# A change to a kernel

A Trainium2 kernel in Tile for eight cores. Each change is traced through the code before it is run; then its result is given, and at the end why.

## The inputs

From the reference program:

~~~python
kernel_name = 'mk_macaron_d1_jaxref_r8_c641a3'
~~~

The reference program's inputs, by name, type and shape, before any split over the cores:

~~~text
L0_attn_x: bfloat16 [4, 1024, 128]
L0_attn_gamma: bfloat16 [128]
L0_attn_w_q: bfloat16 [128, 1024]
L0_attn_w_kv: bfloat16 [128, 2048]
L0_attn_null_kv: bfloat16 [16, 4, 64]
L0_attn_q_scale: bfloat16 [64]
L0_attn_k_scale: bfloat16 [64]
L0_attn_w_out: bfloat16 [1024, 128]
L0_ffn_Wc: bfloat16 [128, 32, 4]
L0_ffn_bc: bfloat16 [32, 4]
L0_ffn_W1: bfloat16 [32, 4, 128, 32]
L0_ffn_b1: bfloat16 [32, 4, 32]
L0_ffn_W2: bfloat16 [32, 4, 128, 32]
L0_ffn_b2: bfloat16 [32, 4, 128]
~~~

## The kernel

This version passes the check below.

~~~python
import math
import ml_dtypes
import numpy as np
import concourse.bass as bass
from concourse import mybir
from concourse.libnrt import PhysicalAddress
from concourse.kernels.custom_comms.operand import DstId, remote_transfer
from concourse.kernels.custom_comms.subchip_allgather import NODE, plan
from concourse.masks import make_identity
A = mybir.AluOpType
F = mybir.ActivationFunctionType
AX = mybir.AxisListType
BF = mybir.dt.bfloat16
FP = mybir.dt.float32
NPBF = ml_dtypes.bfloat16
HEADS, DH, N, D = 16, 64, 1024, 128
SLOTS, PAIRS = 8, 4
KR = DH + 6
EPS = 1e-5
NEG = -30000.0
GROUPS = [list(range(8))]
def input_shard_spec():
    return {
        "L0_attn_x": (("core_a", "core_b"), "hbm", None),
        "L0_ffn_W1": (("core_a", "core_b", "hbm"), None, None, None),
        "L0_ffn_W2": (("core_a", "core_b", "hbm"), None, None, None),
    }
def _slopes():
    start = 2.0 ** (-(2.0 ** (-(math.log2(HEADS) - 3.0))))
    return np.array([start * start**i for i in range(HEADS)], dtype=np.float32).astype(np.float64)
def _split3(v):
    hi = v.astype(NPBF)
    r = v - hi.astype(np.float64)
    mid = r.astype(NPBF)
    lo = (r - mid.astype(np.float64)).astype(NPBF)
    return np.stack([hi, mid, lo], axis=-1)
AUG = PAIRS * 8 * 2 * 2 * 6
C_MASK, C_M16, C_SEL, C_NUL, C_END = AUG, AUG + 128, AUG + 144, AUG + 272, AUG + 278
def _tables():
    sl = _slopes()
    tab = np.zeros((2, 128, C_END), NPBF)
    p = np.arange(128)
    for h in range(2):
        aug = np.ones((128, PAIRS, 8, 2, 2, 6), NPBF)
        for s in range(SLOTS):
            for u in range(8):
                pos = _split3(sl[2 * s + h] * (128.0 * u + p))
                aug[:, s // 2, u, 0, s % 2, 3:6] = pos
                aug[:, s // 2, u, 1, s % 2, 0:3] = -pos
        tab[h, :, :AUG] = aug.reshape(128, AUG)
        tab[h, :, C_MASK:C_M16] = np.where(p[:, None] > p[None, :], NEG, 0.0).astype(NPBF)
        row = np.arange(128)
        tab[h, :, C_M16:C_SEL] = ((row[:, None] // 2) % 16 == np.arange(16)[None]).astype(NPBF)
        for k in range(2):
            for s in range(SLOTS):
                r = k * 8 + s
                tab[h, r, C_SEL:C_NUL] = ((row // 32 == s // 2) & (row // 16 % 2 == s % 2) & (row % 2 == k)).astype(NPBF)
                tab[h, r, C_NUL : C_NUL + 3] = 1.0
                tab[h, r, C_NUL + 3 : C_END] = _split3(np.array(sl[2 * s + h] * (k - 2.0)))
    tie = np.tile((np.arange(32, dtype=np.float32) * np.float32(1e-6 / 31.0))[None], (128, 1))
    oh = np.zeros((32, 32, 64), NPBF)
    oh[np.arange(32), np.arange(32)] = 1.0
    return tab, tie, oh.reshape(32, 2048), np.zeros((64, SLOTS * N), NPBF)
def _pair_exchange(tc, nc, name, out, sends):
    with tc.collective(replica_groups=GROUPS, shared_outs=[out], sems=1, stream=name) as cc:
        (sem,) = cc.sems
        for arm in tc.SwitchCoreId([mybir.EngineType.Pool], n=NODE):
            me = plan(2, arm.node_id_4 & 1)[arm.pa.phys]
            tr = []
            for par, w in enumerate(me.writes):
                pa = PhysicalAddress.from_phys(w.dst)
                src, dst = sends(me.rank, par)
                tr.append(
                    remote_transfer(
                        dst_ids=[DstId(rid=pa.rid, pnc=pa.pnc)],
                        dma_engine_mask=w.engines,
                        remote_sem=sem.sem,
                        src=src,
                        dst=dst,
                    )
                )
            cc.remote_dma_fused(tr)
        cc.wait_inc(sem, 16, acquire=[out])
def kernel(tc, ins, outs):
    nc = tc.nc
    tab_np, tie_np, oh_np, zer_np = _tables()
    tab_dr = nc.inline_tensor(tab_np, name="const_tab")
    tie_dr = nc.inline_tensor(tie_np, name="tie_tab")
    oh_dr = nc.inline_tensor(oh_np, name="oh_tab")
    zer_dr = nc.inline_tensor(zer_np, name="zer_tab")
    pid = nc.partition_id()
    half = pid % 2
    with (
        tc.sbuf_pool(name="cst", bufs=1) as cst,
        tc.sbuf_pool(name="wrk", bufs=1) as wrk,
        tc.sbuf_pool(name="rot", bufs=2) as rot,
    ):
        x0 = cst.tile([128, 4, 128], BF, name="x0")
        w1l = cst.tile([128, 512], BF, name="w1l")
        w2l = cst.tile([128, 512], BF, name="w2l")
        nc.sync.dma_start(out=x0[:], in_=ins["L0_attn_x"][0].rearrange("(t p) d -> p t d", p=128))
        nc.scalar.dma_start(
            out=w2l[:].rearrange("p (e f) -> p e f", f=32), in_=ins["L0_ffn_W2"].rearrange("e s d f -> d (e s) f")
        )
        nc.sync.dma_start(
            out=w1l[:].rearrange("p (e f) -> p e f", f=32), in_=ins["L0_ffn_W1"].rearrange("e s d f -> d (e s) f")
        )
        nc.scalar.preload_act_table_set("natural_log_exp_and_others")
        with tc.manual_schedule(engines={mybir.EngineType.Pool}):
            ident = cst.tile([128, 128], BF, name="ident")
            make_identity(nc, ident[:])
            wc = cst.tile([128, 128], BF, name="wc")
            nc.sync.dma_start(out=wc[:], in_=ins["L0_ffn_Wc"].rearrange("d e s -> d (e s)"))
            bcb = cst.tile([128, 1], BF, name="bcb")
            nc.sync.dma_start(out=bcb[:], in_=ins["L0_ffn_bc"].rearrange("e (s o) -> (e s) o", o=1))
            tie = cst.tile([128, 32], FP, name="tie")
            nc.sync.dma_start(out=tie[:], in_=tie_dr[:])
            b1 = cst.tile([32, 128], BF, name="b1")
            nc.sync.dma_start(out=b1[:], in_=ins["L0_ffn_b1"].rearrange("e s f -> e (s f)"))
            onehot = cst.tile([32, 2048], BF, name="onehot")
            nc.sync.dma_start(out=onehot[:], in_=oh_dr[:])
            b2 = cst.tile([128, 128], BF, name="b2")
            nc.sync.dma_start(out=b2[:], in_=ins["L0_ffn_b2"].rearrange("e s d -> (e s) d"))
            epst = cst.tile([128, 2], FP, name="epst")
            nc.vector.memset(epst[:, 0:1], EPS)
            nc.vector.memset(epst[:, 1:2], EPS * EPS)
            hb = cst.tile([128, 32, 4, 16], BF, name="hb")
            nc.vector.memset(hb[:], 0.0)
            KA = cst.tile([128, SLOTS, N], BF, name="KA")
            QA = cst.tile([128, SLOTS, N], BF, name="QA")
            w1 = cst.tile([128, 8, 512], BF, name="w1")
            w2 = cst.tile([128, 8, 512], BF, name="w2")
            w2t = cst.tile([128, 512], BF, name="w2t")
            with tc.psum_pool(name="psw", bufs=1) as psw:
                pw = psw.tile([128, 4, 128], BF, name="pw")
                for e in range(4):
                    nc.tensor.transpose(pw[:, e, :], w2l[:, e * 128 : (e + 1) * 128], ident[:])
                nc.scalar.copy(w2t[:], pw[:].rearrange("p e d -> p (e d)"))
            with tc.collective(replica_groups=GROUPS, shared_outs=[w1[:], w2[:]], sems=2, stream="w") as cc:
                s1, s2 = cc.sems
                n1 = cc.remote_dma_broadcast_einops(w1[:], w1l[:], remote_sem=s1, repeat="R p f -> S p R f")
                n2 = cc.remote_dma_broadcast_einops(w2[:], w2t[:], remote_sem=s2, repeat="R p f -> S p R f")
                cc.wait_inc(s1, n1, acquire=[w1[:]])
                cc.wait_inc(s2, n2, acquire=[w2[:]])
        w1f = w1[:].rearrange("p r f -> p (r f)")
        w2f = w2[:].rearrange("p r f -> p (r f)")
        def head_cols(ap2):
            return ap2.rearrange("c (s t d) -> c s t d", t=2, d=DH)[:, :, bass.ds(half, 1), :].rearrange("c s o d -> c s (o d)")
        wkq = cst.tile([128, 2, 512], BF, name="wkq")
        wv = cst.tile([128, 512], BF, name="wv")
        for t, src in (
            (wkq[:, 0], ins["L0_attn_w_kv"][:, 0:1024]),
            (wkq[:, 1], ins["L0_attn_w_q"][:, :]),
            (wv[:], ins["L0_attn_w_kv"][:, 1024:2048]),
        ):
            nc.sync.dma_start(out=t.rearrange("c (s d) -> c s d", d=DH), in_=head_cols(src))
        gam = cst.tile([128, 1], BF, name="gam")
        nc.sync.dma_start(out=gam[:], in_=ins["L0_attn_gamma"].rearrange("(d o) -> d o", o=1))
        tab = cst.tile([128, C_END], BF, name="tab")
        nc.sync.dma_start(out=tab[:], in_=tab_dr[bass.ds(half, 1)].rearrange("o p c -> (o p) c"))
        qs = cst.tile([64, 2], BF, name="qs")
        nc.sync.dma_start(out=qs[:, 0:1], in_=ins["L0_attn_q_scale"].rearrange("(d o) -> d o", o=1))
        nc.sync.dma_start(out=qs[:, 1:2], in_=ins["L0_attn_k_scale"].rearrange("(d o) -> d o", o=1))
        nkv = cst.tile([16, 2, DH], BF, name="nkv")
        nv = ins["L0_attn_null_kv"].rearrange("(s t) (k c) d -> k t s (c d)", t=2, c=2)
        for k in range(2):
            nc.sync.dma_start(
                out=nkv[8 * k : 8 * k + 8].rearrange("s c d -> s (c d)"),
                in_=nv[k, bass.ds(half, 1)].rearrange("o s f -> (o s) f"),
            )
        wo = cst.tile([128, PAIRS, 128], BF, name="wo")
        wov = ins["L0_attn_w_out"].rearrange("(p l t d) m -> l t d p m", l=2, t=2, d=DH)
        for l in range(2):
            nc.sync.dma_start(
                out=wo[64 * l : 64 * l + 64],
                in_=wov[l, bass.ds(half, 1)].rearrange("o d p m -> (o d) p m"),
            )
        for t in (KA, QA):
            nc.sync.dma_start(out=t[64:128].rearrange("p s n -> p (s n)"), in_=zer_dr[:])
        def consts():
            nc.gpsimd.memset(NK[:], 0.0)
            nc.gpsimd.memset(pn[:], 0.0)
            nc.gpsimd.tensor_copy(
                KQB[:, :, :, DH:KR], tab[:, 0:AUG].rearrange("p (a b) -> p a b", b=6).rearrange("p (q a) b -> p q a b", q=PAIRS)
            )
            nc.gpsimd.memset(vaug[:, :, :, DH : DH + 1], 1.0)
            nc.gpsimd.memset(c8[:], 1.0)
            qsf = cst.tile([64, 2], FP, name="qsf")
            nc.gpsimd.tensor_copy(qsf[:], qs[:])
            nc.gpsimd.tensor_tensor(c8[0:64], qsf[:, 0:1], qsf[:, 1:2], op=A.mult)
            nc.gpsimd.tensor_scalar(c8[0:64], c8[0:64], 8.0, None, op0=A.mult)
            nsq = cst.tile([16, DH], FP, name="nsq")
            nc.gpsimd.tensor_tensor(nsq[:], nkv[:, 0], nkv[:, 0], op=A.mult)
            nss = cst.tile([16, 1], FP, name="nss")
            nc.vector.tensor_reduce(nss[:], nsq[:], axis=AX.X, op=A.add)
            nc.vector.tensor_scalar_max(nss[:], nss[:], 1e-24)
            nc.scalar.activation(nss[:], nss[:], F.Ln)
            nc.scalar.activation(nss[:], nss[:], F.Exp, scale=-0.5)
            ntok = cst.tile([16, KR], BF, name="ntok")
            nc.vector.tensor_scalar(ntok[:, 0:DH], nkv[:, 0], nss[:, 0:1], None, op0=A.mult)
            nc.vector.tensor_copy(ntok[:, DH:KR], tab[0:16, C_NUL:C_END])
            nvb = cst.tile([16, DH + 1], BF, name="nvb")
            nc.gpsimd.memset(nvb[:], 1.0)
            nc.gpsimd.tensor_copy(nvb[:, 0:DH], nkv[:, 1])
            bk = bankP([128, 16], BF)
            nc.tensor.transpose(bk[0:KR, :], ntok[:], ident[0:16, 0:16])
            nc.vector.tensor_copy(NK[0:KR, :], bk[0:KR, :])
            bk = bankP([128, DH + 1])
            nc.tensor.matmul(bk[:], lhsT=tab[0:16, C_SEL:C_NUL], rhs=nvb[:], start=True, stop=True)
            vb = cst.tile([128, DH + 1], BF, name="vb")
            nc.vector.tensor_copy(vb[:], bk[:])
            nc.gpsimd.tensor_tensor(
                VN[:].rearrange("r l t d -> r (l t) d"),
                vb[:].unsqueeze(1).broadcast_to((128, 16, DH + 1)),
                tab[:, C_M16:C_SEL].unsqueeze(2).broadcast_to((128, 16, DH + 1)),
                op=A.mult,
            )
        KQB = cst.tile([128, PAIRS, 32, KR], BF, name="KQB")
        vaug = cst.tile([128, 8, SLOTS, DH + 1], BF, name="vaug")
        NK = cst.tile([128, 16], BF, name="NK")
        VN = cst.tile([128, 2, 8, DH + 1], BF, name="VN")
        pn = cst.tile([128, PAIRS, 128], BF, name="pn")
        PNT = cst.tile([128, PAIRS, 128], BF, name="PNT")
        c8 = cst.tile([128, 1], FP, name="c8")
        gamf = cst.tile([128, 1], FP, name="gamf")
        bcf = cst.tile([128, 1], FP, name="bcf")
        nc.vector.tensor_copy(bcf[:], bcb[:])
        def ffn_banks(ps):
            return [
                lambda shape, dt=FP, tag=tag, n=n: ps.tile(shape, dt, tag=tag, name="b" + tag, bufs=n)
                for tag, n in (("A", 4), ("O", 2), ("P", 2))
            ]
        bankA = bankO = bankP = None
        def layernorm(x, name, twice):
            st = wrk.tile([128, 4, nc.vector.BN_STATS_DIM], FP, name=name + "st")
            mv = wrk.tile([128, 4, 2], FP, name=name + "mv")
            for t in range(4):
                nc.vector.bn_stats(st[:, t, :], x[:, t, :])
                nc.vector.bn_aggr(mv[:, t, :], st[:, t, :])
            r = wrk.tile([128, 4], FP, name=name + "r")
            if twice:
                nc.scalar.activation(r[:], mv[:, :, 1], F.Ln, scale=1.0 + EPS, bias=epst[:, 1:2])
            else:
                nc.scalar.activation(r[:], mv[:, :, 1], F.Ln, bias=epst[:, 0:1])
            nc.scalar.activation(r[:], r[:], F.Exp, scale=-0.5)
            xh = wrk.tile([128, 4, 128], BF, name=name + "xh")
            for t in range(4):
                nc.vector.tensor_scalar(
                    xh[:, t, :], x[:, t, :], mv[:, t, 0:1], r[:, t : t + 1], op0=A.subtract, op1=A.mult
                )
            return xh
        def transpose4(src, bank):
            for t in range(4):
                nc.tensor.transpose(bank[:, t, :], src[:, t, :], ident[:])
        def ffn(x, out, name):
            xh = layernorm(x, name, False)
            pt = bankA([128, 4, 128], BF)
            transpose4(xh, pt)
            xT = wrk.tile([128, 512], BF, name=name + "xT")
            nc.scalar.copy(xT[:], pt[:].rearrange("p t c -> p (t c)"))
            pl = bankA([128, 512])
            nc.tensor.matmul(pl[:], lhsT=wc[:], rhs=xT[:], start=True, stop=True)
            lt = wrk.tile([128, 16, 32], FP, name=name + "lt")
            nc.vector.scalar_tensor_tensor(
                lt[:],
                pl[:].rearrange("p (n t) -> p n t", t=32),
                bcf[:, 0:1],
                tie[:].unsqueeze(1).broadcast_to((128, 16, 32)),
                op0=A.add,
                op1=A.add,
            )
            mx = wrk.tile([128, 16], FP, name=name + "mx")
            nc.vector.tensor_reduce(mx[:], lt[:], axis=AX.X, op=A.max)
            pmT = wrk.tile([128, 4, 128], BF, name=name + "pmT")
            nc.vector.tensor_tensor(
                pmT[:].rearrange("p a (g t) -> p (a g) t", t=32),
                lt[:],
                mx[:].unsqueeze(2).broadcast_to((128, 16, 32)),
                op=A.is_equal,
            )
            pp = bankA([128, 4, 128], BF)
            transpose4(pmT, pp)
            pm = wrk.tile([128, 4, 128], BF, name=name + "pm")
            nc.scalar.copy(pm[:], pp[:])
            pt2 = wrk.tile([128, 128, 16], BF, name=name + "pt2")
            for g in range(4):
                bk = (bankO if g % 2 == 0 else bankP)([128, 4, 128])
                for t in range(4):
                    nc.tensor.matmul(
                        bk[:, t, :],
                        lhsT=xh[32 * g : 32 * g + 32, t, :],
                        rhs=pm[32 * g : 32 * g + 32, t, :],
                        start=True,
                        stop=True,
                        tile_position=(32 * g, 0),
                    )
                eng = nc.vector.tensor_copy if g % 2 == 0 else nc.scalar.copy
                eng(pt2[:, :, 4 * g : 4 * g + 4].rearrange("d e t -> d t e"), bk[:])
            rps = wrk.tile([128, 16, 128], BF, name=name + "rps")
            for q in range(4):
                bk = bankA([128, 8, 4, 16])
                nc.tensor.matmul(
                    bk[:].rearrange("p e s n -> p (e s n)"),
                    lhsT=b1[:],
                    rhs=onehot[:, q * 512 : (q + 1) * 512],
                    start=True,
                    stop=False,
                    skip_group_check=True,
                )
                for e in range(8):
                    ee = 8 * q + e
                    nc.tensor.matmul(
                        bk[:, e].rearrange("p s n -> p (s n)"),
                        lhsT=w1f[:, ee * 128 : (ee + 1) * 128],
                        rhs=pt2[:, 4 * ee : 4 * ee + 4, :].rearrange("p s n -> p (s n)"),
                        start=False,
                        stop=(e == 7),
                        skip_group_check=True,
                    )
                for s in range(4):
                    o = hb[32 * s : 32 * s + 32, 8 * q : 8 * q + 8, s, :]
                    i = bk[32 * s : 32 * s + 32, :, s, :]
                    if s % 2 == 0:
                        nc.vector.tensor_scalar_max(o, i, 0.0)
                    else:
                        nc.scalar.activation(o, i, F.Relu)
                b2k = (bankO if q % 2 == 0 else bankP)([128, 8, 4, 16])
                for e in range(8):
                    ee = 8 * q + e
                    nc.tensor.matmul(
                        b2k[:, e].rearrange("p s n -> p (s n)"),
                        lhsT=w2f[:, ee * 128 : (ee + 1) * 128],
                        rhs=hb[:, ee].rearrange("p s n -> p (s n)"),
                        start=True,
                        stop=True,
                    )
                eng = nc.vector.tensor_copy if q % 2 == 0 else nc.scalar.copy
                eng(
                    rps[:, :, 32 * q : 32 * q + 32].rearrange("d n e -> d e n"),
                    b2k[:].rearrange("p e s n -> p (e s) n"),
                )
            rts = wrk.tile([128, 16, 128], BF, name=name + "rts")
            for h in range(4):
                bk = bankA([128, 4, 128], BF)
                for j in range(4):
                    nc.tensor.transpose(bk[:, j, :], rps[:, 4 * h + j, :], ident[:])
                eng = nc.vector.tensor_copy if h % 2 == 0 else nc.scalar.copy
                eng(rts[:, 4 * h : 4 * h + 4, :], bk[:])
            res = bankP([128, 4, 128])
            for t in range(4):
                nc.tensor.matmul(
                    res[:, t, :], lhsT=pmT[:, t, :], rhs=b2[:], start=(t == 0), stop=False, skip_group_check=True
                )
            for g in range(4):
                for t in range(4):
                    nc.tensor.matmul(
                        res[32 * g : 32 * g + 32, t, :],
                        lhsT=pmT[:, t, 32 * g : 32 * g + 32],
                        rhs=rts[:, 4 * g + t, :],
                        start=False,
                        stop=True,
                        tile_position=(0, 32 * g),
                        skip_group_check=True,
                    )
            nc.vector.scalar_tensor_tensor(out[:], res[:], 0.5, x[:], op0=A.mult, op1=A.add)
        x1 = wrk.tile([128, 4, 128], FP, name="x1")
        with tc.psum_pool(name="psf1", bufs=1) as ps:
            bankA, bankO, bankP = ffn_banks(ps)
            with tc.manual_schedule(engines={mybir.EngineType.Pool}):
                consts()
            ffn(x0, x1, "f1")
            nc.vector.tensor_copy(gamf[:], gam[:])
            xn = layernorm(x1, "at", True)
            pt = bankA([128, 4, 128], BF)
            transpose4(xn, pt)
            xTo = wrk.tile([128, 512], BF, name="xTo")
            nc.vector.tensor_scalar(xTo[:], pt[:].rearrange("p t c -> p (t c)"), gamf[:, 0:1], None, op0=A.mult)
            XT = wrk.tile([128, 2, 512], BF, name="XT")
            _pair_exchange(tc, nc, "x1", XT[:], lambda me, dst: (xTo[:], XT[:, me, :]))
            XTf = XT[:].rearrange("p h c -> p (h c)")
        OT = wrk.tile([128, PAIRS, N], BF, name="OT")
        rl = wrk.tile([128, PAIRS, 2, 2, 4], FP, name="rl")
        part = wrk.tile([128, 2, 4, 128], BF, name="part")
        with tc.psum_pool(name="psa", bufs=1) as ps:
            def bankS():
                return ps.tile([128, 2, 512], FP, tag="S", name="bS", bufs=2)
            def bankO(shape, dt=FP):
                return ps.tile(shape, dt, tag="O", name="bO", bufs=2)
            def bankP(shape, dt=FP):
                return ps.tile(shape, dt, tag="P", name="bP", bufs=2)
            def prep_v(u):
                bk = bankO([128, 512]) if u < 4 else bankP([128, 512])
                nc.tensor.matmul(bk[:], lhsT=XTf[:, u * 128 : (u + 1) * 128], rhs=wv[:], start=True, stop=True)
                eng = nc.scalar.copy if u < 4 else nc.vector.tensor_copy
                eng(vaug[:, u, :, 0:DH], bk[:].rearrange("p (s d) -> p s d", d=DH))
            def prep_a(p, uu, early=False):
                bk = bankP([128, 8, DH])
                for i in range(2):
                    u = 2 * uu + i
                    nc.tensor.matmul(
                        bk[:, 4 * i : 4 * i + 4, :].rearrange("p a d -> p (a d)"),
                        lhsT=XTf[:, u * 128 : (u + 1) * 128],
                        rhs=wkq[:, :, p * 128 : (p + 1) * 128],
                        start=True,
                        stop=True,
                    )
                sq = rot.tile([128, 8, DH], FP, name="sq")
                nc.scalar.activation(sq[:], bk[:], F.Square)
                ss = rot.tile([128, 8], FP, name="ss")
                nc.vector.tensor_reduce(ss[:], sq[:], axis=AX.X, op=A.add)
                nc.vector.tensor_scalar_max(ss[:], ss[:], 1e-24)
                rr = rot.tile([128, 8], FP, name="rr")
                nc.scalar.activation(rr[:], ss[:], F.Ln)
                nc.scalar.activation(rr[:], rr[:], F.Exp, scale=-0.5)
                nc.vector.tensor_tensor(
                    KQB[:, p, 8 * uu : 8 * uu + 8, 0:DH], bk[:], rr[:].unsqueeze(2).broadcast_to((128, 8, DH)), op=A.mult
                )
            def prep_b(p, uu, early=False):
                bk = bankP([128, 2, 2, 2, 128], BF)
                for kq in range(2):
                    for l in range(2):
                        for i in range(2):
                            nc.tensor.transpose(
                                bk[0:KR, kq, l, i, :], KQB[:, p, 8 * uu + 4 * i + 2 * kq + l, :], ident[:]
                            )
                c = slice(uu * 256, uu * 256 + 256)
                nc.vector.tensor_copy(
                    KA[0:KR, 2 * p : 2 * p + 2, c], bk[0:KR, 0].rearrange("r l i c -> r l (i c)")
                )
                nc.vector.tensor_scalar(
                    QA[0:KR, 2 * p : 2 * p + 2, c],
                    bk[0:KR, 1].rearrange("r l i c -> r l (i c)"),
                    c8[0:KR, 0:1],
                    None,
                    op0=A.mult,
                )
            def null_keys(p, qb):
                bk = bankP([128, 2, 4, 2])
                for l in range(2):
                    s = 2 * p + l
                    for t in range(4):
                        c = qb * 512 + t * 128
                        nc.tensor.matmul(
                            bk[:, l, t, :], lhsT=QA[:, s, c : c + 128], rhs=NK[:, s :: 8], start=True, stop=True
                        )
                nc.scalar.activation(
                    pn[:, p, 32 * p : 32 * p + 32].rearrange("q (l t k) -> q l t k", l=2, k=2)[:, :, 4 * qb : 4 * qb + 4, :],
                    bk[:],
                    F.Exp,
                )
                bt = bankP([128, 128], BF)
                nc.tensor.transpose(bt[:], pn[:, p, :], ident[:])
                nc.vector.tensor_copy(PNT[:, p, :], bt[:])
            steps = [(p, qb, u) for p in range(PAIRS) for qb in range(2) for u in range(4 * qb + 3, -1, -1)]
            live = {}
            def emit_s(i):
                p, qb, u = steps[i]
                q0 = qb * 512
                c0 = max(0, 128 * u - q0)
                w = 512 - c0
                diag = 128 * u >= q0
                S = bankS()
                for l in range(2):
                    s = 2 * p + l
                    m = diag and p == 0
                    nc.tensor.matmul(
                        S[:, l, 0:w],
                        lhsT=KA[:, s, u * 128 : (u + 1) * 128],
                        rhs=QA[:, s, q0 + c0 : q0 + 512],
                        start=True,
                        stop=not m,
                        skip_group_check=True,
                    )
                    if m:
                        nc.tensor.matmul(
                            S[:, l, 0:128],
                            lhsT=ident[:],
                            rhs=tab[:, C_MASK:C_M16],
                            start=False,
                            stop=True,
                            skip_group_check=True,
                        )
                P = rot.tile([128, 2, 512], BF, name="P", bufs=4)
                nc.scalar.activation(P[:, :, 0:w], S[:, :, 0:w], F.Exp)
                if diag and p > 0:
                    nc.gpsimd.affine_select(
                        P[:, :, 0:128],
                        P[:, :, 0:128],
                        pattern=[[0, 2], [1, 128]],
                        compare_op=A.is_ge,
                        fill=0.0,
                        base=0,
                        channel_multiplier=-1,
                    )
                live[i] = (P, c0)
            def emit_pv(i):
                p, qb, u = steps[i]
                P, c0 = live.pop(i)
                if u == 4 * qb + 3:
                    O = [bankO([128, 4, DH + 1]) for _ in range(2)]
                    live["O"] = O
                    for l in range(2):
                        nc.tensor.matmul(
                            O[l][:].rearrange("q t d -> q (t d)"),
                            lhsT=PNT[:, p, :],
                            rhs=VN[:, l, 4 * qb : 4 * qb + 4, :].rearrange("r t d -> r (t d)"),
                            start=True,
                            stop=False,
                            skip_group_check=True,
                        )
                O = live["O"]
                for l in range(2):
                    for t in range(c0 // 128, 4):
                        nc.tensor.matmul(
                            O[l][:, t, :],
                            lhsT=P[:, l, t * 128 - c0 : t * 128 - c0 + 128],
                            rhs=vaug[:, u, 2 * p + l, :],
                            start=False,
                            stop=(u == 0),
                            skip_group_check=True,
                        )
            def normalise(p, qb):
                O = live["O"]
                On = rot.tile([128, 4, 2, DH], BF, name="On")
                for l in range(2):
                    nc.vector.reciprocal(rl[:, p, qb, l], O[l][:, :, DH])
                    nc.vector.tensor_tensor(
                        On[:, :, l, :],
                        O[l][:, :, 0:DH],
                        rl[:, p, qb, l].unsqueeze(2).broadcast_to((128, 4, DH)),
                        op=A.mult,
                    )
                return On
            def to_ot(p, qb, On):
                bk = bankP([128, 4, 128], BF)
                for t in range(4):
                    nc.tensor.transpose(bk[:, t, :], On[:, t].rearrange("p l d -> p (l d)"), ident[:])
                nc.vector.tensor_copy(OT[:, p, qb * 512 : qb * 512 + 512], bk[:].rearrange("p t c -> p (t c)"))
            extra = {}
            def at(i, f, *a):
                extra.setdefault(i, []).append((f, a))
            base = {}
            for i, (p, qb, u) in enumerate(steps):
                base.setdefault((p, qb), i)
            at(0, prep_a, 0, 2)
            at(0, prep_a, 0, 3)
            at(1, prep_b, 0, 2)
            at(1, prep_b, 0, 3)
            for u in range(4, 8):
                at(u - 4, prep_v, u)
            at(3, null_keys, 0, 1)
            for p in range(PAIRS):
                b = base[(p, 1)]
                if p + 1 < PAIRS:
                    f = base[(p, 0)]
                    span = [f + 1, f + 3, f + 5, f + 7] if p else [f + 3, f + 5, f + 6, f + 7]
                    for uu in range(4):
                        at(span[uu], prep_a, p + 1, uu)
                        at(span[uu] + 2, prep_b, p + 1, uu)
                    at(base[(p + 1, 0)] - 2, null_keys, p + 1, 0)
                    at(base[(p + 1, 1)] - 2, null_keys, p + 1, 1)
            with tc.manual_schedule(engines={mybir.EngineType.PE, mybir.EngineType.Activation, mybir.EngineType.DVE, mybir.EngineType.Pool}):
                for u in range(2):
                    prep_a(0, u, True)
                for u in range(2):
                    prep_b(0, u, True)
                for u in range(4):
                    prep_v(u)
                null_keys(0, 0)
                emit_s(0)
                emit_s(1)
                pend = []
                for i, (p, qb, u) in enumerate(steps):
                    emit_pv(i)
                    if u == 0:
                        pend.append((i, p, qb, normalise(p, qb)))
                    if i + 2 < len(steps):
                        emit_s(i + 2)
                    for f, a in extra.get(i, []):
                        f(*a)
                    if pend and pend[0][0] < i:
                        to_ot(*pend.pop(0)[1:])
                for e in pend:
                    to_ot(*e[1:])
            for qb in range(2):
                bk = bankP([128, 4, 128])
                for t in range(4):
                    for p in range(PAIRS):
                        c = qb * 512 + t * 128
                        nc.tensor.matmul(
                            bk[:, t, :], lhsT=OT[:, p, c : c + 128], rhs=wo[:, p, :], start=(p == 0), stop=(p == PAIRS - 1)
                        )
                nc.vector.tensor_copy(part[:, qb], bk[:])
        rec = wrk.tile([128, 2, 4, 128], BF, name="rec")
        _pair_exchange(
            tc,
            nc,
            "x2",
            rec[:],
            lambda me, dst: (part[:, dst].rearrange("p t d -> p (t d)"), rec[:, me].rearrange("p t d -> p (t d)")),
        )
        x2 = wrk.tile([128, 4, 128], FP, name="x2")
        nc.vector.tensor_tensor(x2[:], rec[:, 0], rec[:, 1], op=A.add)
        nc.vector.tensor_tensor(x2[:], x2[:], x1[:], op=A.add)
        x3 = wrk.tile([128, 4, 128], BF, name="x3")
        with tc.psum_pool(name="psf2", bufs=1) as ps:
            bankA, bankO, bankP = ffn_banks(ps)
            ffn(x2, x3, "f2")
        every = wrk.tile([128, 8, 512], BF, name="every")
        with tc.collective(replica_groups=GROUPS, shared_outs=[every[:]], sems=1, stream="o") as cc:
            (so,) = cc.sems
            n = cc.remote_dma_broadcast_einops(
                every[:], x3[:].rearrange("p t d -> p (t d)"), remote_sem=so, repeat="R p f -> S p R f"
            )
            cc.wait_inc(so, n, acquire=[every[:]])
        for b in range(4):
            for h in range(2):
                eng = nc.sync if h == 0 else nc.scalar
                eng.dma_start(
                    out=outs[0][b, h * 512 : (h + 1) * 512].rearrange("(t p) d -> p t d", p=128),
                    in_=every[:, 2 * b + h].rearrange("p (t d) -> p t d", d=128),
                )
~~~

## The check

Each version is built for the chip and then run in the instruction-level simulator with its race detector on. The run must end, and the outputs must be finite and agree with the reference within bounds. A version can fail by a data race, a semaphore race, a deadlock, NaN or inf, wrong values, a read of memory that it has not written, or a refusal by the build. The simulator fills memory that was never written with NaN and refuses most reads of bytes that still belong to an earlier tile. Tile gives a tile its slot at its first write; tiles of one tag take their slots in the order in which the code first writes them, while other ready work may be reordered; a deadlock over slots is found when the kernel is built.

## Change 1, to the kernel above

~~~diff
--- before.py
+++ after.py
@@ -185,6 +185,7 @@
             )
             nc.gpsimd.memset(vaug[:, :, :, DH : DH + 1], 1.0)
             nc.gpsimd.memset(c8[:], 1.0)
+            nc.gpsimd.memset(mhalf[:], -0.5)
             qsf = cst.tile([64, 2], FP, name="qsf")
             nc.gpsimd.tensor_copy(qsf[:], qs[:])
             nc.gpsimd.tensor_tensor(c8[0:64], qsf[:, 0:1], qsf[:, 1:2], op=A.mult)
@@ -222,6 +223,7 @@
         pn = cst.tile([128, PAIRS, 128], BF, name="pn")
         PNT = cst.tile([128, PAIRS, 128], BF, name="PNT")
         c8 = cst.tile([128, 1], FP, name="c8")
+        mhalf = cst.tile([128, 8], FP, name="mhalf")
         gamf = cst.tile([128, 1], FP, name="gamf")
         bcf = cst.tile([128, 1], FP, name="bcf")
         nc.vector.tensor_copy(bcf[:], bcb[:])
@@ -388,13 +390,11 @@
                 return ps.tile(shape, dt, tag="O", name="bO", bufs=2)
             def bankP(shape, dt=FP):
                 return ps.tile(shape, dt, tag="P", name="bP", bufs=2)
-            def prep_v(u):
-                bk = bankO([128, 512]) if u < 4 else bankP([128, 512])
+            def prep_v(u, bk, eng):
                 nc.tensor.matmul(bk[:], lhsT=XTf[:, u * 128 : (u + 1) * 128], rhs=wv[:], start=True, stop=True)
-                eng = nc.scalar.copy if u < 4 else nc.vector.tensor_copy
                 eng(vaug[:, u, :, 0:DH], bk[:].rearrange("p (s d) -> p s d", d=DH))
-            def prep_a(p, uu, early=False):
-                bk = bankP([128, 8, DH])
+            unit = {}
+            def proj(p, uu, bk):
                 for i in range(2):
                     u = 2 * uu + i
                     nc.tensor.matmul(
@@ -404,19 +404,30 @@
                         start=True,
                         stop=True,
                     )
-                sq = rot.tile([128, 8, DH], FP, name="sq")
-                nc.scalar.activation(sq[:], bk[:], F.Square)
-                ss = rot.tile([128, 8], FP, name="ss")
+            def unit_a(p, uu):
+                bk = bankP([128, 8, DH])
+                proj(p, uu, bk)
+                raw = rot.tile([128, 8, DH], FP, name="raw", bufs=3)
+                nc.gpsimd.tensor_copy(raw[:], bk[:])
+                sq = rot.tile([128, 8, DH], FP, name="sq", bufs=3)
+                nc.gpsimd.tensor_tensor(sq[:], raw[:], raw[:], op=A.mult)
+                unit[p, uu] = (raw, sq)
+            def unit_norm(p, uu):
+                raw, sq = unit[p, uu]
+                ss = rot.tile([128, 8], FP, name="ss", bufs=4)
                 nc.vector.tensor_reduce(ss[:], sq[:], axis=AX.X, op=A.add)
                 nc.vector.tensor_scalar_max(ss[:], ss[:], 1e-24)
-                rr = rot.tile([128, 8], FP, name="rr")
-                nc.scalar.activation(rr[:], ss[:], F.Ln)
-                nc.scalar.activation(rr[:], rr[:], F.Exp, scale=-0.5)
+                rr = rot.tile([128, 8], FP, name="rr", bufs=4)
+                nc.gpsimd.tensor_tensor(rr[:], ss[:], mhalf[:], op=A.pow)
+                unit[p, uu] = (raw, rr)
+            def unit_scale(p, uu):
+                raw, rr = unit.pop((p, uu))
                 nc.vector.tensor_tensor(
-                    KQB[:, p, 8 * uu : 8 * uu + 8, 0:DH], bk[:], rr[:].unsqueeze(2).broadcast_to((128, 8, DH)), op=A.mult
-                )
-            def prep_b(p, uu, early=False):
-                bk = bankP([128, 2, 2, 2, 128], BF)
+                    KQB[:, p, 8 * uu : 8 * uu + 8, 0:DH], raw[:], rr[:].unsqueeze(2).broadcast_to((128, 8, DH)), op=A.mult
+                )
+            def unit_b(p, uu, bk=None):
+                if bk is None:
+                    bk = bankP([128, 2, 2, 2, 128], BF)
                 for kq in range(2):
                     for l in range(2):
                         for i in range(2):
@@ -434,7 +445,7 @@
                     None,
                     op0=A.mult,
                 )
-            def null_keys(p, qb):
+            def null_a(p, qb):
                 bk = bankP([128, 2, 4, 2])
                 for l in range(2):
                     s = 2 * p + l
@@ -448,6 +459,7 @@
                     bk[:],
                     F.Exp,
                 )
+            def null_b(p, qb):
                 bt = bankP([128, 128], BF)
                 nc.tensor.transpose(bt[:], pn[:, p, :], ident[:])
                 nc.vector.tensor_copy(PNT[:, p, :], bt[:])
@@ -539,49 +551,87 @@
             extra = {}
             def at(i, f, *a):
                 extra.setdefault(i, []).append((f, a))
-            base = {}
-            for i, (p, qb, u) in enumerate(steps):
-                base.setdefault((p, qb), i)
-            at(0, prep_a, 0, 2)
-            at(0, prep_a, 0, 3)
-            at(1, prep_b, 0, 2)
-            at(1, prep_b, 0, 3)
+            def start():
+                bx = bankS()
+                banks = [bankP([128, 8, DH]), bankP([128, 8, DH])]
+                banks += [bx[:, h].rearrange("p (a d) -> p a d", d=DH) for h in range(2)]
+                sqs, rrs = [], []
+                for uu in range(4):
+                    proj(0, uu, banks[uu])
+                    if uu < 2:
+                        prep_v(uu, bankO([128, 512]), nc.scalar.copy)
+                    sq = rot.tile([128, 8, DH], FP, name="sq", bufs=3)
+                    nc.scalar.activation(sq[:], banks[uu][:], F.Square)
+                    sqs.append(sq)
+                by = ps.tile([128, 2, 1024], BF, tag="S", name="bS", bufs=2)
+                for uu in range(4):
+                    ss = rot.tile([128, 8], FP, name="ss", bufs=4)
+                    nc.vector.tensor_reduce(ss[:], sqs[uu][:], axis=AX.X, op=A.add)
+                    nc.vector.tensor_scalar_max(ss[:], ss[:], 1e-24)
+                    rr = rot.tile([128, 8], FP, name="rr", bufs=4)
+                    nc.gpsimd.tensor_tensor(rr[:], ss[:], mhalf[:], op=A.pow)
+                    rrs.append(rr)
+                    def scale(v):
+                        nc.vector.tensor_tensor(
+                            KQB[:, 0, 8 * v : 8 * v + 8, 0:DH],
+                            banks[v][:],
+                            rrs[v][:].unsqueeze(2).broadcast_to((128, 8, DH)),
+                            op=A.mult,
+                        )
+                    if uu == 1:
+                        for v in range(2):
+                            scale(v)
+                        for v in range(2):
+                            unit_b(0, v, by[:, v].rearrange("p (a b c d) -> p a b c d", a=2, b=2, c=2))
+                        for v in range(2, 4):
+                            prep_v(v, bankO([128, 512]), nc.scalar.copy)
+                        null_a(0, 0)
+                        emit_s(0)
+                        null_b(0, 0)
+                for v in range(2, 4):
+                    scale(v)
+                for v in range(2, 4):
+                    unit_b(0, v)
+                emit_s(1)
             for u in range(4, 8):
-                at(u - 4, prep_v, u)
-            at(3, null_keys, 0, 1)
-            for p in range(PAIRS):
-                b = base[(p, 1)]
-                if p + 1 < PAIRS:
-                    f = base[(p, 0)]
-                    span = [f + 1, f + 3, f + 5, f + 7] if p else [f + 3, f + 5, f + 6, f + 7]
-                    for uu in range(4):
-                        at(span[uu], prep_a, p + 1, uu)
-                        at(span[uu] + 2, prep_b, p + 1, uu)
-                    at(base[(p + 1, 0)] - 2, null_keys, p + 1, 0)
-                    at(base[(p + 1, 1)] - 2, null_keys, p + 1, 1)
-            with tc.manual_schedule(engines={mybir.EngineType.PE, mybir.EngineType.Activation, mybir.EngineType.DVE, mybir.EngineType.Pool}):
-                for u in range(2):
-                    prep_a(0, u, True)
-                for u in range(2):
-                    prep_b(0, u, True)
-                for u in range(4):
-                    prep_v(u)
-                null_keys(0, 0)
-                emit_s(0)
-                emit_s(1)
+                at(u - 4, lambda u: prep_v(u, bankP([128, 512]), nc.vector.tensor_copy), u)
+            at(1, null_a, 0, 1)
+            at(2, null_b, 0, 1)
+            for p in range(1, PAIRS):
+                b = 12 * (p - 1)
+                for uu in range(4):
+                    k = b + 3 * uu
+                    at(k, unit_a, p, uu)
+                    at(k + 2, unit_norm, p, uu)
+                    at(k + 3, unit_scale, p, uu)
+                    at(k + 4, unit_b, p, uu)
+                at(b + 10, null_a, p, 0)
+                at(b + 11, null_b, p, 0)
+                at(b + 14, null_a, p, 1)
+                at(b + 15, null_b, p, 1)
+            with tc.manual_schedule(
+                engines={
+                    mybir.EngineType.PE,
+                    mybir.EngineType.Activation,
+                    mybir.EngineType.DVE,
+                    mybir.EngineType.Pool,
+                }
+            ):
+                start()
                 pend = []
-                for i, (p, qb, u) in enumerate(steps):
-                    emit_pv(i)
-                    if u == 0:
-                        pend.append((i, p, qb, normalise(p, qb)))
-                    if i + 2 < len(steps):
+                n = len(steps)
+                for i in range(n + 2):
+                    if i + 2 < n:
                         emit_s(i + 2)
                     for f, a in extra.get(i, []):
                         f(*a)
-                    if pend and pend[0][0] < i:
-                        to_ot(*pend.pop(0)[1:])
-                for e in pend:
-                    to_ot(*e[1:])
+                    if pend:
+                        to_ot(*pend.pop(0))
+                    if 1 <= i <= n:
+                        emit_pv(i - 1)
+                        p, qb, u = steps[i - 1]
+                        if u == 0:
+                            pend.append((p, qb, normalise(p, qb)))
             for qb in range(2):
                 bk = bankP([128, 4, 128])
                 for t in range(4):
~~~

### Trace

**Step 1. The diff, hunk by hunk.**
- `consts()`: a Pool memset of `mhalf` to -0.5.
- Declarations: `mhalf`, `[128, 8]` FP, SBUF pool `cst`.
- `prep_v`: now takes a bank and a copy function. `prep_a` splits into `proj`, `unit_a`, `unit_norm` and `unit_scale`, with `raw` and `sq` (bufs 3), `ss` and `rr` (bufs 4), PSUM tag P, and a dict `unit`.
- `prep_b` becomes `unit_b`, with an optional bank.
- `null_keys` splits into `null_a` and `null_b`.
- The opening becomes `start()`, which borrows two tag-S tiles, `bx` and `by`. The `at(...)` table is renumbered, and the main loop runs `range(n + 2)` with `emit_pv(i - 1)`.

**Step 2. `mhalf`.** Is it written under that name before its first read? `consts()` runs inside the `psf1` block, after the line `mhalf = cst.tile([128, 8], FP, name="mhalf")`. All 8 columns of 128 partitions get -0.5. The first reader is `nc.gpsimd.tensor_tensor(rr[:], ss[:], mhalf[:], op=A.pow)` in `start()`, later in the code and also on Pool. Tile tracks the dependency. `rr`, `ss` and `mhalf` are all SBUF, FP, `[128, 8]`. Whether Pool implements `pow` is not settled by the printed lines, and the Trainium skill does not say. This point stays open.

**Step 3. PSUM budget and the borrowed banks.** Tag S is `[128, 2, 512]` FP, 4 KiB, two slots, 4 banks. Tags O and P hold 2 banks each. The total is 8. `by` is `[128, 2, 1024]` BF, 4 KiB again, so the tag does not grow. `bx[:, h]` is 512 FP values, one whole bank, seen as `[8, 64]`. `by[:, v]` is 1024 BF values, 2 KiB, seen as `2 x 2 x 2 x 128`. Shapes close.

**Step 4. Do the slots in `start()` cycle?** First S writes in order: `bx` (proj 2), `by` (`unit_b(0, 0, ...)`), then the tile of `emit_s(0)`. `bx` is held until `scale(2)` and `scale(3)`. On DVE these follow `null_b(0, 0)`, whose transpose follows `emit_s(0)` on PE. If `emit_s(0)` needed the slot of `bx`, there would be a cycle. But `by` is last read by the DVE copies of `unit_b(0, 0)` and `unit_b(0, 1)`, which precede all of that. Slots come from a free pool, so the slot of `by` serves. `emit_s(1)` then comes after the two late scales, which free the slot of `bx`. No cycle is forced.

The fourth `sq` with bufs=3 needs the reduce of `sqs[0]`. That is first on DVE and depends only on Square 0, so ACT waits at Square 3 and proceeds. For tag P, `banks[0]` and `banks[1]` free at `scale(0)` and `scale(1)`, before `null_a(0, 0)` must write. For tag O, the third and fourth tiles wait for the ACT copies of `prep_v` 0 and 1, issued earlier. These close.

**Step 5. `unit_a`, first call.** The table has `at(k, unit_a, p, uu)` with `p=1`, `b=0`, `uu=0`, so `k=0`. The loop at `i=0` therefore calls `unit_a(1, 0)`. The lines are:

`bk = bankP([128, 8, DH])`
`proj(p, uu, bk)`
`nc.gpsimd.tensor_copy(raw[:], bk[:])`

Where does `bk` live? `bankP` is `ps.tile(shape, dt, tag="P", ...)`, and `ps` comes from `tc.psum_pool(name="psa", bufs=1)`. `proj` writes it with `nc.tensor.matmul`, which can only write PSUM. So the input of the copy is a PSUM tile.

Which engine copies it? It is named outright, `nc.gpsimd`. This is not an `nc.any` call that might be routed elsewhere, and Pool is in the `manual_schedule` set besides. The Trainium skill's PSUM page says GpSimd has no PSUM read or write port, and that any GpSimd op with a PSUM operand fails the compiler back end's verifier. No branch avoids the line: it occurs for p = 1, 2, 3 and uu = 0..3, twelve calls with the same operand.

Was this so before? The old `prep_a` read `bk` only with `nc.scalar.activation(sq[:], bk[:], F.Square)` and a `nc.vector.tensor_tensor`, both engines that reach PSUM. The illegal operand is new.

**Step 6. The other Pool operands.** `nc.gpsimd.tensor_tensor(sq[:], raw[:], raw[:], ...)` uses SBUF only. `start()` squares its banks on ACT and scales on DVE, so its PSUM reads are legal. The only Pool access to PSUM is in `unit_a`.

**Step 7. Indices of the new schedule.** `len(steps)` is 4 × (4 + 8) = 48. For p=1: `unit_b` falls at 4, 7, 10, 13, and `emit_s(12)` is issued at i=10. Step 12 is (1, 0, 3), which reads KA and QA columns 384..511, written by `unit_b(1, 1)` at 7. `emit_s(16)`, (1, 1, 7), is issued at i=14, after `unit_b(1, 3)` at 13. `null_b(1, 0)` at 11 precedes `emit_pv(12)` at i=13. `null_b(1, 1)` at 15 follows that read of PNT and precedes `emit_pv(16)` at i=17.

For p=3, b=24, the last entry is 39, below 48. At the end, `emit_pv(47)` runs at i=48 and its `to_ot` at i=49, the last trip. For p=0, `emit_pv(4)` at i=5 needs `vaug` u=7, prepared at i=3. These orders hold.

**Step 8. Rotating tiles.** For `raw` with bufs=3, `unit_a` is called every three steps and released three steps later at `unit_scale`, so about two are live at once. In the same trip, `unit_scale(p, uu)` at k+3 was registered before the next `unit_a` at that index. No slot trouble shows.

**Step 9. Weighing.** The schedule, slots and indices show no fault. Support for `pow` on Pool remains open, and would fail at the build too. The GpSimd copy out of PSUM is certain, independent of scheduling, and met while building, before any simulated value. The forecast is a refusal by the build at `nc.gpsimd.tensor_copy(raw[:], bk[:])`.

Verdict before the run: the build refuses it (chance of passing: 2 in 100).

### Result

The version was refused by the build.

~~~text
ValueError: I-750 (InstTensorCopy): ins[0], tensor 'bP_746', is in PSUM, which the Pool engine (nc.gpsimd) cannot read or write, and the compiler refuses it. Issue this instruction on nc.vector or nc.scalar, or give it a tensor in SBUF
~~~

## Trying a fix

Step 5 found this fault. The message's I-750 is the `nc.gpsimd.tensor_copy(raw[:], bk[:])` of `unit_a`, and its `ins[0]`, `bP_746`, is the tag-P bank. An engine that reaches PSUM must fill `raw`; `nc.vector` keeps the change's relief of Activation.

~~~diff
--- before.py
+++ after.py
@@ -409,5 +409,5 @@
                 proj(p, uu, bk)
                 raw = rot.tile([128, 8, DH], FP, name="raw", bufs=3)
-                nc.gpsimd.tensor_copy(raw[:], bk[:])
+                nc.vector.tensor_copy(raw[:], bk[:])
                 sq = rot.tile([128, 8, DH], FP, name="sq", bufs=3)
                 nc.gpsimd.tensor_tensor(sq[:], raw[:], raw[:], op=A.mult)
~~~

DVE may read the bank, and the Pool square then touches only SBUF. The copy follows its matmuls and precedes the reduce two trips later, so no slot cycle appears; space is unchanged. The open risk is `pow` on Pool: the refusal came after `start()` had already issued it, which likely means that it is accepted, though a later pass may still refuse it. The borrowed S banks could also hide a slot deadlock. Chance of passing: 77 in 100.

The patched version passed the check.

The run confirms the cause and the engine change. The message is gone, and the checker accepts `pow` on Pool and the borrowed S banks; the patched version was not run on a chip. The patch cures the fault and adds no wait beyond the dependencies of the copy. It gives up only Pool's share of that copy, which VectorE now carries. `nc.scalar.copy` in the same place would also be legal, though it would load Activation again.

## Why change 1 failed

The rule: GpSimd can neither read nor write PSUM. It comes from the PSUM page of the Trainium skill, and the message of the build says the same. Before the change no Pool instruction touched such a bank: `prep_a` left its reads to ScalarE and VectorE, and Pool worked on SBUF tiles alone.

On a chip. The build refuses this version, so no program exists and nothing reaches a chip.

The trace in hindsight. The forecast was right. Step 5 decided it: it followed `bk` to its pool and found the engine fixed by name, in all twelve calls. Step 8 is loose where it says "about two are live at once": in code order it is one `raw` tile, since `unit_scale` at k+3 is registered before the next `unit_a` at that same index. Its conclusion on slots is unaffected. Step 2 left `pow` on Pool open, and the refusal did not settle it. The patched version keeps `nc.gpsimd.tensor_tensor(rr[:], ss[:], mhalf[:], op=A.pow)` and passed, so the check accepts that line. The slots and indices that steps 4 and 7 found sound passed too.

To carry over. When a change moves an instruction to `nc.gpsimd`, trace each operand, input and output, to the pool that made its tile. If one comes from a PSUM pool, leave the instruction on an engine that reaches PSUM, or give Pool an SBUF tile instead, which for an input means a copy by VectorE or ScalarE first.
